# A change to a kernel

A Trainium2 kernel in raw Bass. Each change is traced through the code before it is run; then its result is given, and at the end why.

## The inputs

From the reference program:

~~~python
kernel_name = 'mk_flamingo_gated_d4_seqx_r8_2bd6b6'
~~~

The reference program's inputs, by name, type and shape:

~~~text
x: float32 [4, 512, 128]
ctx_1024: float32 [4, 77, 128]
mask_1x1xSxS2_ik0: int32 [1, 1, 512, 77]
g_xattn: float32 [4]
g_ffn: float32 [4]
L0_xattn_Wq: float32 [1024, 128]
L0_xattn_Wk: float32 [1024, 128]
L0_xattn_Wv: float32 [1024, 128]
L0_xattn_Wu: float32 [128, 1024]
L0_xattn_bu: float32 [128]
L0_xattn_qn_w: float32 [64]
L0_xattn_qn_b: float32 [64]
L0_xattn_kn_w: float32 [64]
L0_xattn_kn_b: float32 [64]
L0_ffn_W1: float32 [128, 512]
L0_ffn_b1: float32 [512]
L0_ffn_W2: float32 [512, 128]
L0_ffn_b2: float32 [128]
L1_xattn_gamma_media: float32 [128]
L1_xattn_beta_media: float32 [128]
L1_xattn_gamma_lat: float32 [128]
L1_xattn_beta_lat: float32 [128]
L1_xattn_Wq: float32 [128, 1024]
L1_xattn_bq: float32 [1024]
L1_xattn_Wkv: float32 [128, 2048]
L1_xattn_bkv: float32 [2048]
L1_xattn_Wo: float32 [1024, 128]
L1_xattn_bo: float32 [128]
L1_ffn_gate_w: float32 [128, 8]
L1_ffn_fc_w: float32 [8, 128, 512]
L1_ffn_proj_w: float32 [8, 512, 128]
L2_xattn_Wq: float32 [128, 128]
L2_xattn_Wkv: float32 [256, 128]
L2_xattn_Wo: float32 [128, 128]
L2_ffn_cn_w1: float32 [128, 128]
L2_ffn_cn_b1: float32 [128]
L2_ffn_cn_w2: float32 [128, 64]
L2_ffn_cn_b2: float32 [64]
L2_ffn_cn_w3: float32 [64, 32]
L2_ffn_cn_b3: float32 [32]
L2_ffn_cn_w4: float32 [32, 1]
L2_ffn_cn_b4: float32 [1]
L2_ffn_gc_w1: float32 [128, 64]
L2_ffn_gc_b1: float32 [64]
L2_ffn_gc_w2: float32 [64, 32]
L2_ffn_gc_b2: float32 [32]
L2_ffn_gc_w3: float32 [32, 1]
L2_ffn_gc_b3: float32 [1]
L2_ffn_adaptive_range: float32 [1]
L3_xattn_wq_w: float32 [128, 128]
L3_xattn_wq_b: float32 [128]
L3_xattn_wk_w: float32 [128, 128]
L3_xattn_wk_b: float32 [128]
L3_xattn_wv_w: float32 [128, 128]
L3_xattn_wv_b: float32 [128]
L3_xattn_wo_w: float32 [128, 128]
L3_xattn_wo_b: float32 [128]
L3_ffn_Wr: float32 [128, 8]
L3_ffn_br: float32 [8]
L3_ffn_W1: float32 [8, 128, 512]
L3_ffn_b1: float32 [8, 512]
L3_ffn_W2: float32 [8, 512, 128]
L3_ffn_b2: float32 [8, 128]
~~~

## The kernel

This version passes the check below. Parts that the changes do not touch are left out, as marked.

~~~python
from contextlib import ExitStack
import numpy as np
import concourse.bass as bass
from concourse import mybir
B, L, D = 4, 512, 128
PAIRS, NS = 2, 2
NT = L // 128
KEYS = 77
CHUNKS = 5
ROWS8 = 8 * KEYS
H0, DH0 = 16, 64
H1 = 8
E, FT = 8, 4
PC = 8
EPS = 1e-5
# ... lines 16 to 20 left out
AX = mybir.AxisListType.X
# ... lines 22 to 36 left out
    at, out = 0, {}
# ... lines 38 to 47 left out
    def mark(self, *event):
        self.n += 1
        assert event not in self.seen
        self.seen[event] = self.n
        return self.sem, 1
    def at(self, *event):
        return self.value(self.order.get(event, 1) + self.credit)
# ... lines 55 to 58 left out
TILES0 = [(s, k) for s in range(NS) for k in (4, 0, 1, 2, 3)]
# ... lines 60 to 65 left out
def schedule():
    big, turn, gen = Rotor(S0, S1), Rotor(T0, T1), Rotor(G0, G1)
    wide = Rotor(S0, S1, T0, T1)
    st = []
    def do(kind, *args):
        st.append((kind, args))
    def norm_stats(l, s):
        do("norm_stats", l, s)
    def norm_apply(l, s):
        if l == 2:
            do("norm_again", l, s)
        do("norm_apply", l, s)
    def norm(l, s):
        norm_stats(l, s)
        norm_apply(l, s)
    def norm_turn(l, s):
        do("norm_turn", l, s, gen())
    def gates(l, s, *parts):
        for part in parts or range(3):
            do("gates", l, s, part)
    def hidden(l, s, e, *fs):
        for f in fs or range(FT):
            do("hidden", l, s, e, f, wide())
    def choosing(l, s):
        return {2: (lambda: norm_turn(l, s),), 3: (lambda: do("logits", l, s, gen()), lambda: gates(l, s, 0)),
                4: (lambda: gates(l, s, 1),), 5: (lambda: gates(l, s, 2),)}
    def small_attention(l, before={}):
        units = [(s, hf, t) for s in range(NS) for t in range(NT) for hf in range(2)]
        n, late, slots = len(units), 5 if l == 0 else 6, {}
        for k in range(n + late):
# ... lines 96 to 106 left out
            if k == 8 + late:
                norm_stats(l + 1, 0)
            if k == 9 + late:
                norm_apply(l + 1, 0)
            if k >= 6 and k % 2 == 0 and l:
                s, _, t = units[k - 5]
                do("turn_heads", l, s, t, gen())
            if k > late and (k - late) % 2:
                s, _, t = units[k - late]
                do("project_tile", l, s, t, gen())
            if 4 <= k < n + 4:
                do("mix_values", l, *units[k - 4], k - 4, gen())
# ... lines 119 to 125 stand in the diff
        do("repeat_context", s)
    norm(0, 0)
    for s in range(NS):
        do("clear_keys0", s)
    def values0(s):
# ... lines 131 to 133 left out
    tiles = TILES0
    for n in range(len(tiles) + 2):
# ... lines 136 to 138 left out
        if n == 0:
            norm_turn(0, 0)
        if n == 3:
            norm_stats(0, 1)
        if n == 4:
            norm_apply(0, 1)
        if n == 5:
            norm_turn(0, 1)
# ... lines 147 to 154 left out
            do("head_root", *tiles[n])
        before = slot
    for s in range(NS):
        do("media_norm", s)
    small_attention(0, {1: (lambda: values0(1),),
# ... lines 160 to 167 stand in the diff
    def values1(s):
        return [("values1", s, c, h) for c in (4, 0, 1, 2, 3) for h in range(2)]
    def heads1(s, h):
        do("queries1", s, h, gen())
        do("keys1", s, h, gen())
    units = [(s, h, t) for s in range(NS) for h in range(H1) for t in range(NT)]
    n, half = len(units), H1 * NT
    norm_turn(2, 0)
    for step in values1(0):
        do(*step, gen())
    do("ffn_out", 1, gen())
    heads1(0, 0)
    for k in range(n + 6):
# ... lines 181 to 183 left out
        if k == 3:
            norm_stats(2, 1)
        if k == 4:
            norm_apply(2, 1)
        if k == half // 4:
            norm_turn(2, 1)
        if 0 <= k - half // 4 - 4 < 10:
            do(*values1(1)[k - half // 4 - 4], gen())
        for s in range(NS):
            if 0 <= k - half * (s + 1) - 4 < NT:
                do("project_tile", 2, s, k - half * (s + 1) - 4, gen())
        if k == half + 9:
            norm_stats(3, 0)
        if k == half + 10:
            norm_apply(3, 0)
        if 4 <= k < n + 4:
            do("mix_values1", *units[k - 4], k - 4, gen())
# ... lines 201 to 205 left out
        if k == half + 12:
            norm_turn(3, 0)
        if k == half + 13:
            do("logits", 3, 0, gen())
        if 0 <= k - half - 14 < 3:
            gates(3, 0, k - half - 14)
        if n < k < n + 5:
            hidden(3, 0, (k - n - 1) // 2, *((0, 1), (2, 3))[(k - n - 1) % 2])
    for t in range(2, NT):
        do("project_tile", 2, 1, t, gen())
    norm(3, 1)
    def moe(l, s, between={}):
        for e in range(E + 1):
            if e < E and (s or e > 1):
                hidden(l, s, e)
            for step in between.get(e, ()):
                step()
            if e == 2 and l == 7:
                do("gate_bias", s, gen())
            if e:
                do("expert_out", l, s, e - 1, gen())
    moe(3, 0, choosing(3, 1))
    norm(4, 0)
    for s in range(NS):
        do("sum_columns", s)
    moe(3, 1, {2: (lambda: norm_turn(4, 0),), 3: (lambda: do("project_heads", 4, 0, gen(), turn(), turn(), big()),)})
# ... lines 232 to 255 stand in the diff
                do("cycle_out", 0, gen())
                norm_stats(6, 0)
            else:
                norm_apply(6, 0)
        if n >= late:
            cycle(1, n - late)
            if n - late < 4:
                do("global_net", 1, n - late, gen() if n - late < 3 else None)
        if n == 18:
            norm_turn(6, 0)
        if n == 19:
# ... lines 267 to 277 stand in the diff
def program(nc, dram, known):
    steps = schedule()
    it = [0]
    signals = {}
    with ExitStack() as ctx:
        def sb(name, shape, dt=F32):
            return ctx.enter_context(nc.sbuf_tensor(name, shape, dt))
        def signal(name, order=None, credit=0):
            signals[name] = Signal(ctx.enter_context(nc.semaphore(name)), known, it, name, order, credit)
            return signals[name]
        W = {}
        group_of = {}
        group_tiles = {}
        for gname, parts in W_GROUPS:
            cols, total = columns(parts)
            group_tiles[gname] = sb("w_" + gname, [128, total])
            for name, (a, n) in cols.items():
                W[name] = group_tiles[gname][:, a:a + n]
                group_of[name] = gname
        vcols, nv = columns(VECS)
        vec = sb("vec", [128, nv])
        rcols, nr = columns(ROWS)
        rows = sb("rows", [E, nr])
        def V(name, i=0, p=128):
            a = vcols[name][0] + i
            return vec[0:p, a:a + 1]
        def R(name, p=1):
            a, n = rcols[name]
            return rows[0:p, a:a + n]
        ident = W["ident"]
# ... lines 308 to 313 stand in the diff
        scaled = sb("scaled", [128, 16])
        gates_t = sb("gates_t", [128, 8])
        x = sb("x", [128, NS, NT, 128])
        ctxT = sb("ctxT", [128, NS * KEYS])
        ctx_again = sb("ctx_again", [128, NS, 128 * CHUNKS])
        ctx_rows = sb("ctx_rows", [KEYS, NS, 128])
        xn = sb("xn", [128, NS, NT, 128])
        xnT = sb("xnT", [128, NS, L])
        stat = sb("stat", [128, NS, NT, 6])
        mv = sb("mv", [128, NS, NT, 2])
        ve = sb("ve", [128, NS, 2, NT])
        rs = sb("rs", [128, NS, 3, NT])
        mstat = sb("mstat", [KEYS, NS, 6])
        mmv = sb("mmv", [KEYS, NS, 4])
        mn = sb("mn", [KEYS, NS, 128])
        mnT = sb("mnT", [128, NS, KEYS])
        hn = sb("hn", [128, 5, 16])
        arenaA = sb("arenaA", [128, 5120])
        arenaB = sb("arenaB", [128, 5 * L])
        arenaD = sb("arenaD", [128, 5120])
        arenaC = sb("arenaC", [128, 8 * L])
        probs = sb("probs", [128, 4464])
        nmax = sb("nmax", [128, 4, 8])
        rsum = sb("rsum", [128, 4, 2, 8])
        qh = sb("qh", [128, 2, L])
        kh = sb("kh", [128, 2, L])
        kmedia = sb("kmedia", [128, NS, H1, KEYS])
        gt = sb("gt", [128, NS, 8, NT * E])
        gl = sb("gl", [128, NS, 8])
        psum = ctx.enter_context(nc.psum_tensor("psum", [128, 8 * 512], F32))
        qT0 = [a[:, 0:4096].rearrange("p (m q) -> p m q", m=8) for a in (arenaA, moe)]
        sq = arenaC[:, 0:1024]
        qn = arenaC[:, 1024:3072].rearrange("p (i n) -> p i n", i=2)
        rot, cur = [qh, kh], kh
        W["fc"], W["pj"] = moe[:, 0:4096], moe[:, 4096:8192]
        own_head = W["own_head"].rearrange("p (c h) -> p c h", h=8)
        own_pair = [W["own_head"].rearrange("p (m n) -> p m n", n=10)[:, :, 8 * d:8 * d + 2] for d in range(2)]
# ... lines 351 to 364 left out
        net = arenaA[:, 0:8 * L].rearrange("p (i q) -> p i q", i=8)
        unit_probs = [probs[:, i * 616:(i + 1) * 616] for i in range(4)]
        row_probs = [probs[:, i * 589:(i + 1) * 589] for i in range(4)]
        def slot(i, cols=None, p=128, at=0, p0=0):
            base = 1024 * i if i < 2 else 2048 + 512 * (i - 2)
            cols = cols if cols is not None else (1024 if i < 2 else 512)
            return psum[p0:p0 + p, base + at:base + at + cols]
# ... lines 372 to 386 left out
        filled = [signal(f"filled_{i}") for i in range(6)]
        free = [signal(f"free_{i}", order=f"filled_{i}", credit=1) for i in range(6)]
        dve_step = signal("dve_step")
        stats_ready = signal("stats_ready")
        var_ready = signal("var_ready")
        rstd_ready = signal("rstd_ready")
        xn_ready = signal("xn_ready")
        mvar_ready = signal("mvar_ready")
# ... lines 395 to 401 stand in the diff
        probs_ready = signal("probs_ready")
        probs1_ready = signal("probs1_ready")
        nmax_ready = signal("nmax_ready")
        kbd0_clear = signal("kbd0_clear")
# ... lines 406 to 413 left out
        coup_ready = signal("coup_ready")
# ... lines 415 to 419 left out
        def reader_did(*event):
            for i in range(6):
                if event in known[f"filled_{i}"]:
                    return free[i].at(*event)
            return free[0].at(*event)
# ... lines 425 to 432 left out
        def _(sp):
# ... lines 434 to 440 left out
            def pair_moves(pair, last):
# ... lines 442 to 444 left out
                sp.wait_ge(*reader_did("out", 3, 1, E - 1))
# ... lines 446 to 449 left out
                for s in range(NS):
                    sp.wait_ge(*reader_did("out", 7, s, E - 1))
# ... lines 452 to 469 left out
        def _(pe):
# ... lines 471 to 474 left out
            def read(i, *event):
                if event not in known[f"filled_{i}"]:
                    pe.wait_ge(*reader_did(*event))
            def mm(out, lhsT, rhs, start=True, stop=True):
                return nc.tensor.matmul(out, lhsT, rhs, start=start, stop=stop)
            def tr(out, in_, p):
                return nc.tensor.transpose(out, in_, ident[0:p, 0:p])
            def norm_turn(l, s, i):
                pe.wait_ge(*xn_ready.at(l, s))
                take(i)
                for t in range(NT):
                    last = tr(slot(i, 128, at=128 * t), xn[:, s, t, :], 128)
                last.then_inc(*filled[i].mark("norm", l, s))
# ... lines 488 to 516 left out
            def scores(l, s, hf, t, i):
                if l == 0:
                    read(i, "tq", s, 3, 1)
                else:
                    pe.wait_ge(*(rotated.at(l, s) if l == 4 else reader_did("q", l, s)))
# ... lines 522 to 564 left out
            def project_rows(out, l, s, t):
                w, n, bias = {0: ("wu0", 8, "bu"), 2: ("wo1", 8, "bo1"), 4: ("wo2", 1, None), 6: ("wo3", 1, "bo3")}[l]
# ... lines 567 to 577 left out
            def hidden(l, s, e, f, i):
                w = {1: "f0a", 3: "fc", 7: "fc"}[l]
                if l == 1:
                    need(pe, w)
                elif e == 0 and f == 0:
                    pe.wait_ge(loaded_moe.sem, it[0] * 32 + (16 if l == 3 else 32))
                read(i, "norm", l, s)
                take(i)
                c = 512 * e + 128 * f
                mm(slot(i, L), W[w][:, c:c + 128], xnT[:, s, :]).then_inc(*filled[i].mark("hid", l, s, e, f))
# ... lines 588 to 608 left out
            def values1(s, c, h, i):
# ... lines 610 to 613 left out
                mm(slot(i, 512, p), lhs, W["wv1"][:, 512 * h:512 * h + 512]).then_inc(*filled[i].mark("v1", s, c, h))
# ... lines 615 to 622 left out
            def queries1(s, h, i):
                take(i)
                mm(slot(i, L), W["wq1"][:, 128 * h:128 * h + 128], xnT[:, s, :]).then_inc(*filled[i].mark("q1", s, h))
            def keys1(s, h, i):
                take(i)
                mm(slot(i, L), W["wk1"][:, 128 * h:128 * h + 128], xnT[:, s, :]).then_inc(*filled[i].mark("k1", s, h))
            def scores1(s, h, t, i):
# ... lines 630 to 634 left out
                mm(slot(i, KEYS, at=512), q, kmedia[:, s, h, :]).then_inc(*filled[i].mark("s1", s, h, t))
# ... lines 636 to 652 left out
            def logits(l, s, i):
# ... lines 654 to 657 left out
                for t in range(NT):
                    last = mm(slot(i, E, at=E * t), xnT[:, s, t * 128:(t + 1) * 128], W[w], stop=l == 3)
                    if l == 7:
                        last = mm(slot(i, E, at=E * t), ones[:, :], R("br3"), start=False)
                last.then_inc(*filled[i].mark("logits", l, s))
            def gate_bias(s, i):
# ... lines 664 to 668 left out
                read(i, "gT", s)
                take(i)
                for t in range(NT):
                    last = mm(slot(i, 128, at=128 * t), gT[:, t * 128:(t + 1) * 128], R("b2_3", E))
                last.then_inc(*filled[i].mark("gb", s))
            def project_heads(l, s, i, j, k, n):
# ... lines 675 to 677 left out
                read(i, "norm", l, s)
                take(i)
                last = mm(slot(i, KEYS), W[wk], cT)
                if l == 4:
                    last = mm(slot(i, KEYS, at=KEYS), W[wkr], cT)
                last.then_inc(*filled[i].mark("kv", l, s))
                take(j)
                mm(slot(j, L), W[wq], xnT[:, s, :]).then_inc(*filled[j].mark("q", l, s))
                if l == 4:
                    take(k)
                    mm(slot(k, L), W[wqr], xnT[:, s, :]).then_inc(*filled[k].mark("qr", l, s))
                take(n)
                for c in range(CHUNKS):
                    last = mm(slot(n, 128, at=128 * c), ctx_again[:, s, 128 * c:128 * (c + 1)], W[wv], stop=l == 4)
                    if l == 6:
                        last = mm(slot(n, 128, at=128 * c), ones[:, :], R("vb3"), start=False)
                last.then_inc(*filled[n].mark("val", l, s))
            def global_net(s, part, i):
                if part == 3:
                    return
                if part == 0:
                    pe.wait_ge(*mean_ready.at(s))
                else:
                    read(i, "g", s, part - 1)
                take(i)
# ... lines 703 to 728 stand in the diff
                last.then_inc(*filled[i].mark("cyo", s))
            parts = dict(norm_turn=norm_turn, values0=values0, queries0=queries0, turn_queries=turn_queries,
                         scores=scores, turn_probs=turn_probs, mix_values=mix_values, project_tile=project_tile, turn_heads=turn_heads,
                         hidden=hidden, ffn_out=ffn_out, expert_out=expert_out, media_turn=media_turn,
                         values1=values1, media_keys1=media_keys1, queries1=queries1, keys1=keys1,
                         scores1=scores1, turn_probs1=turn_probs1, mix_values1=mix_values1, logits=logits,
                         gate_bias=gate_bias, project_heads=project_heads, global_net=global_net,
                         cycle=cycle, cycle_out=cycle_out)
# ... lines 737 to 746 left out
        def _(act):
            def f(out, in_, func, **kw):
                return nc.scalar.activation(out, in_, func, **kw)
            def norm_turn(l, s, i):
                act.wait_ge(*filled[i].at("norm", l, s))
                if l == 2:
                    last = f(xnT[:, s, :], slot(i, L), ACT.Identity, scale=V("gl"), bias=V("bl"))
                else:
                    last = f(xnT[:, s, :], slot(i, L), ACT.Copy)
                last.then_inc(*free[i].mark("norm", l, s))
# ... lines 757 to 759 left out
                c = ctxT[:, s * KEYS:(s + 1) * KEYS]
                f(ctx_again[:, s, 0:ROWS8].rearrange("p (h k) -> p h k", h=8), c.unsqueeze(1).broadcast_to([128, 8, KEYS]),
                  ACT.Copy)
                f(ctx_again[:, s, ROWS8:], c[:, 0:128 * CHUNKS - ROWS8], ACT.Copy).then_inc(*context_set.mark(s))
            def head_norm(s, k, i):
# ... lines 765 to 778 stand in the diff
                act.wait_ge(*filled[i].at("tq", s, k, h))
                src = slot(i).rearrange("p (m c) -> p m c", m=4)[:, :, 0:p] if k < 4 else \
                    slot(i)[:, :].rearrange("p (m c) -> p m c", m=4)[:, :, 0:KEYS]
                if k == 4:
                    act.wait_ge(*kbd0_clear.at(s))
                    for r in range(2):
                        half, a, b = slice(64 * r, 64 * r + 64), vcols["kw"][0], vcols["kb"][0]
                        last = f(kbd0[s][half, 4 * h:4 * h + 4, r, :], src[half, :, :], ACT.Identity,
                                 scale=vec[half, a:a + 1], bias=vec[half, b:b + 1])
                else:
                    last = f(qT0[s][:, 4 * h:4 * h + 4, k * 128:(k + 1) * 128], src, ACT.Identity,
                             scale=scaled[:, 0:1], bias=scaled[:, 1:2])
                last.then_inc(*free[i].mark("tq", s, k, h))
            def exp(l, s, hf, t, i, k):
                if by_head(l, k):
                    act.wait_ge(*unit_max.at(l, s, hf, t))
                    for h in range(8):
                        last = f(unit_probs[k % 4][:, KEYS * h:KEYS * (h + 1)], slot(i, KEYS, at=512 * (h // 4) + KEYS * (h % 4)),
                                 ACT.Exp, bias=nmax[:, k % 4, h:h + 1])
                    last.then_inc(*free[i].mark("sc", l, s, hf, t))
                    return
                act.wait_ge(*reader_did("sc", l, s, hf, t))
                f(unit_probs[k % 4], unit_probs[k % 4], ACT.Exp).then_inc(*exp_ready.mark(l, s, hf, t))
            def turn_probs(l, s, hf, t, k, r, i):
                act.wait_ge(*filled[i].at("tp", l, s, hf, t, r))
                out, src = (pT[k % 4][:, 0:4, :].rearrange("p c q -> p (c q)"), slot(i)) if r == 0 else \
                    (pT[k % 4][0:ROWS8 - 512, 4, :], slot(i, 128, ROWS8 - 512))
                f(out, src, ACT.Copy).then_inc(*free[i].mark("tp", l, s, hf, t, r))
# ... lines 807 to 815 left out
            def hidden(l, s, e, fi, i):
                act.wait_ge(*filled[i].at("hid", l, s, e, fi))
                kw = {1: dict(func=ACT.Relu, bias=V("b1_0", fi)), 3: dict(func=ACT.Gelu),
                      7: dict(func=ACT.Relu, bias=V("b1_3", 4 * e + fi))}[l]
                func = kw.pop("func")
                f((hid_after if (l, s) == (1, 1) else hid[:, (e + s) % 2])[:, fi, :], slot(i, L), func, **kw).then_inc(*free[i].mark("hid", l, s, e, fi))
            def media_turn(s, i):
                act.wait_ge(*filled[i].at("media", s))
                f(mnT[:, s, :], slot(i, KEYS), ACT.Identity, scale=V("gm"), bias=V("bm"))\
# ... lines 825 to 831 left out
            def media_keys1(s, h, i):
                act.wait_ge(*filled[i].at("km1", s, h))
                for m in range(4):
                    last = f(kmedia[:, s, 4 * h + m, :], slot(i, KEYS, at=KEYS * m), ACT.Identity,
                             bias=V("bk1", 4 * h + m))
                last.then_inc(*free[i].mark("km1", s, h))
            def queries1(s, h, i):
                act.wait_ge(*filled[i].at("q1", s, h))
                f(qh[:, h % 2, :], slot(i, L), ACT.Identity, scale=float(128 ** -0.5), bias=scaled[:, 2 + h:3 + h])\
                    .then_inc(*free[i].mark("q1", s, h))
            def softmax1(s, h, t, k, i):
                act.wait_ge(*nmax_ready.at(s, h, t))
                f(row_probs[k % 4], slot(i, 589), ACT.Exp, bias=nmax[:, k % 4, 0:1], accum_out=rsum[:, k % 4, 0, 0:1])\
                    .then_inc(*free[i].mark("s1", s, h, t))
            def turn_probs1(s, h, t, k, r, i):
                act.wait_ge(*filled[i].at("tp1", s, h, t, r))
                out, src = (pT[k % 4][:, 0:4, :].rearrange("p c q -> p (c q)"), slot(i)) if r == 0 else \
                    (pT[k % 4][0:KEYS, 4, :], slot(i, 128, KEYS))
                f(out, src, ACT.Copy).then_inc(*free[i].mark("tp1", s, h, t, r))
            def gates(l, s, part):
                if part:
                    return
                act.wait_ge(*reader_did("logits", l, s))
                f(gt[:, s, 1, :], gt[:, s, 0, :], ACT.Exp).then_inc(*gate_exp.mark(l, s))
            def global_net(s, part, i):
                if part == 3:
                    return
                act.wait_ge(*filled[i].at("g", s, part))
                if part < 2:
                    p, b = ((64, "gb1"), (32, "gb2"))[part]
                    last = f(gl[0:p, s, part + 1:part + 2], slot(i, 1, p), ACT.Gelu, bias=V(b, p=p))
# ... lines 863 to 879 stand in the diff
                         values1=values1, media_keys1=media_keys1, queries1=queries1, softmax1=softmax1,
                         turn_probs1=turn_probs1, gates=gates, global_net=global_net, cycle=cycle)
            def load(*groups):
                for g in groups:
                    act.dma_start(group_tiles[g][:], dram["w_" + g]).then_inc(loaded[g].sem, 16)
# ... lines 885 to 888 left out
            f(gates_t[:, :], vec[:, a:a + 8], ACT.Tanh).then_inc(gates_tanh.sem, 1)
# ... lines 890 to 897 left out
        def _(pool):
            def norm_stats(l, s, again=False):
                pool.wait_ge(*var_ready.at(l, s, again))
                nc.gpsimd.tensor_tensor(rs[:, s, int(again), :], ve[:, s, int(again), :], half_power[:, 0:NT], ALU.pow)\
                    .then_inc(*rstd_ready.mark(l, s, again))
            def norm_again(l, s):
                norm_stats(l, s, True)
# ... lines 905 to 908 left out
            def project_heads(l, s, i, j, k, n):
                need(pool, "block")
                pool.wait_ge(*reader_did("kv", l, s))
                nc.gpsimd.tensor_tensor(kbd[s], rot[s][:, 1, 0:KEYS].unsqueeze(1).broadcast_to([128, 16, KEYS]),
                                        W["block"].unsqueeze(2).broadcast_to([128, 16, KEYS]), ALU.mult)\
# ... lines 914 to 938 left out
        def _(dve):
            auto = [0]
            def link(ins):
                auto[0] += 1
                ins.then_inc(*dve_step.mark("link", auto[0]))
                dve.wait_ge(*dve_step.at("link", auto[0]))
            v = nc.vector
            def norm_stats(l, s):
                if l == 0:
                    dve.wait_ge(loaded_x[s].sem, it[0] * 16 + 16)
                if l % 2:
                    dve.wait_ge(*stats_ready.at(l, s, NT - 1))
                else:
                    for t in range(NT):
                        last = v.bn_stats(stat[:, s, t, :], x[:, s, t, :])
                    link(last)
                dve.sem_inc(held_dve.sem, 1)
                for t in range(NT):
                    last = v.bn_aggr(mv[:, s, t, :], stat[:, s, t, :])
                link(last)
                v.tensor_scalar(ve[:, s, 0, :], mv[:, s, :, 1], EPS, None, ALU.add)\
                    .then_inc(*var_ready.mark(l, s, False))
            def norm_again(l, s):
                dve.wait_ge(*rstd_ready.at(l, s, False))
                link(v.tensor_tensor(rs[:, s, 2, :], rs[:, s, 0, :], rs[:, s, 0, :], ALU.mult))
                link(v.tensor_tensor(rs[:, s, 2, :], rs[:, s, 2, :], mv[:, s, :, 1], ALU.mult))
                v.tensor_scalar(ve[:, s, 1, :], rs[:, s, 2, :], EPS, None, ALU.add)\
                    .then_inc(*var_ready.mark(l, s, True))
            def norm_apply(l, s):
                r = 0
                dve.wait_ge(*rstd_ready.at(l, s, l == 2))
                if l == 2:
                    link(v.tensor_tensor(rs[:, s, 2, :], rs[:, s, 0, :], rs[:, s, 1, :], ALU.mult))
                    r = 2
                for t in range(NT):
                    last = v.tensor_scalar(xn[:, s, t, :], x[:, s, t, :], mv[:, s, t, 0:1], rs[:, s, r, t:t + 1],
                                           ALU.subtract, ALU.mult)
                last.then_inc(*xn_ready.mark(l, s))
            def media_norm(s):
                if s == 0:
                    dve.wait_ge(loaded_ctx.sem, it[0] * 32 + 32)
                link(v.bn_stats(mstat[:, s, :], ctx_rows[:, s, :]))
                dve.sem_inc(held_dve.sem, 1)
                link(v.bn_aggr(mmv[:, s, 0:2], mstat[:, s, :]))
                v.tensor_scalar(mmv[:, s, 2:3], mmv[:, s, 1:2], EPS, None, ALU.add).then_inc(*mvar_ready.mark(s))
                dve.wait_ge(*mrstd_ready.at(s))
                v.tensor_scalar(mn[:, s, :], ctx_rows[:, s, :], mmv[:, s, 0:1], mmv[:, s, 3:4],
                                ALU.subtract, ALU.mult).then_inc(*mn_ready.mark(s))
            def values0(s, h, i):
                dve.wait_ge(*filled[i].at("v0", s, h))
                src = slot(i).rearrange("p (m d r c) -> p m d r c", m=4, d=2, r=2)
                for d in range(2):
                    last = v.tensor_tensor(v0[s][:, h, :, d, :, :], src[:, :, d, :, :],
                                           own_pair[d].unsqueeze(3).broadcast_to([128, 4, 2, DH0]), ALU.mult)
                last.then_inc(*free[i].mark("v0", s, h))
# ... lines 994 to 1002 stand in the diff
                if n >= 2:
                    dve.wait_ge(*tensor_did("tq", *TILES0[n - 2], 1))
                link(v.reciprocal(hn[0:p, 2 + 2 * (n % 2), :], hn[0:p, 2 + 2 * (n % 2), :]))
                v.tensor_tensor(qn[0:p, n % 2, :].rearrange("p (h d) -> p h d", h=16),
                                slot(i, 1024, p).rearrange("p (h d) -> p h d", h=16),
                                hn[0:p, 2 + 2 * (n % 2), :].unsqueeze(2).broadcast_to([p, 16, DH0]), ALU.mult)\
                    .then_inc(*free[i].mark("q0", s, k))
            def less_max(l, s, hf, t, i, k):
                dve.wait_ge(*filled[i].at("sc", l, s, hf, t))
                sc = scores_of(i).rearrange("p r (j k) -> p r j k", j=4)
                if l == 6:
# ... lines 1014 to 1019 left out
                    link(last)
                v.tensor_reduce(nmax[:, k % 4, :], sc, AX, ALU.max, negate=True).then_inc(*unit_max.mark(l, s, hf, t))
                if not by_head(l, k):
                    dve.wait_ge(*unit_max.at(l, s, hf, t))
                    nm = nmax[:, k % 4, :].rearrange("p (r j) -> p r j", r=2).unsqueeze(3).broadcast_to([128, 2, 4, KEYS])
                    v.tensor_tensor(unit_probs[k % 4].rearrange("p (r j k) -> p r j k", r=2, j=4), sc, nm, ALU.add)\
                        .then_inc(*free[i].mark("sc", l, s, hf, t))
            def normalise(l, s, hf, t, k):
                dve.wait_ge(*exp_ready.at(l, s, hf, t))
                link(v.tensor_reduce(rsum[:, k % 4, 0, :], unit_probs[k % 4].rearrange("p (h k) -> p h k", h=8),
                                     AX, ALU.add))
                v.reciprocal(rsum[:, k % 4, 1, :], rsum[:, k % 4, 0, :]).then_inc(*rsum_ready.mark(l, s, hf, t))
            def mix_values(l, s, hf, t, k, i):
# ... lines 1033 to 1035 left out
                link(v.reciprocal(rsum[:, k % 4, 1, :], slot(i, 8, at=64)))
                v.tensor_tensor(xn[:, s, t, 64 * hf:64 * hf + 64].rearrange("p (h d) -> p h d", h=8),
                                slot(i, 64).rearrange("p (h d) -> p h d", h=8),
                                rsum[:, k % 4, 1, :].unsqueeze(2).broadcast_to([128, 8, 8]), ALU.mult)\
# ... lines 1040 to 1072 left out
            def keys1(s, h, i):
                dve.wait_ge(*filled[i].at("k1", s, h))
                v.tensor_scalar(kh[:, h % 2, :], slot(i, L), V("bk1", h), None, ALU.add).then_inc(*free[i].mark("k1", s, h))
            def softmax1(s, h, t, k, i):
                dve.wait_ge(*filled[i].at("s1", s, h, t))
                v.tensor_reduce(nmax[:, k % 4, 0:1], slot(i, 589), AX, ALU.max, negate=True).then_inc(*nmax_ready.mark(s, h, t))
                if k:
                    scale_row(k - 1)
            def scale_row(k):
                s, h, t = k // (H1 * NT), k // NT % H1, k % NT
                dve.wait_ge(*reader_did("s1", s, h, t))
# ... lines 1084 to 1092 left out
            def logits(l, s, i):
                dve.wait_ge(*filled[i].at("logits", l, s))
# ... lines 1095 to 1097 left out
                v.tensor_tensor(gt[:, s, 0, :].rearrange("p (t e) -> p t e", t=NT), lg,
                                mx.unsqueeze(2).broadcast_to([128, NT, E]), ALU.add).then_inc(*free[i].mark("logits", l, s))
            def gates(l, s, part):
                te = "p (t e) -> p t e"
                p3 = gt[:, s, 3, :].rearrange(te, t=NT)
                by_j = gt[:, s, 3, :].rearrange(te, t=NT).unsqueeze(2).broadcast_to([128, NT, E, E])
                by_e = gt[:, s, 3, :].rearrange(te, t=NT).unsqueeze(3).broadcast_to([128, NT, E, E])
                c = [cmp[:, n, :].rearrange("p (t e j) -> p t e j", t=NT, e=E) for n in range(3)]
                rank = gt[:, s, 4, :].rearrange(te, t=NT)
                tmp = gt[:, s, 5, :].rearrange(te, t=NT)
                out = gt[:, s, 7, :].rearrange(te, t=NT)
                one = gt[:, s, 2, 0:NT]
                if part == 0:
                    need(dve, "before")
                    dve.wait_ge(*gate_exp.at(l, s))
                    link(v.tensor_reduce(one, gt[:, s, 1, :].rearrange(te, t=NT), AX, ALU.add))
                    link(v.reciprocal(gt[:, s, 2, NT:2 * NT], one))
                    link(v.tensor_tensor(p3, gt[:, s, 1, :].rearrange(te, t=NT),
                                         gt[:, s, 2, NT:2 * NT].unsqueeze(2).broadcast_to([128, NT, E]), ALU.mult))
                elif part == 1:
                    v.tensor_tensor(c[0], by_j, by_e, ALU.is_gt)
                    link(v.tensor_tensor(c[1], by_j, by_e, ALU.is_equal))
                    tri = W["before"].rearrange("p (e j) -> p e j", e=E).unsqueeze(1).broadcast_to([128, NT, E, E])
                    link(v.tensor_tensor(c[1], c[1], tri, ALU.mult))
                    link(v.tensor_tensor(c[0], c[0], c[1], ALU.add))
                else:
                    link(v.tensor_reduce(rank, c[0], AX, ALU.add))
                    if l == 3:
                        link(v.scalar_tensor_tensor(tmp, rank, 2.0, p3, ALU.is_lt, ALU.mult))
                        link(v.tensor_reduce(one, tmp, AX, ALU.add))
                        link(v.reciprocal(gt[:, s, 2, NT:2 * NT], one))
                        link(v.scalar_tensor_tensor(out, tmp, gates_t[:, l:l + 1],
                                                    gt[:, s, 2, NT:2 * NT].unsqueeze(2).broadcast_to([128, NT, E]),
                                                    ALU.mult, ALU.mult))
                    else:
                        link(v.tensor_tensor(c[2], c[0], by_j, ALU.mult))
                        link(v.tensor_reduce(tmp, c[2], AX, ALU.add))
                        link(v.tensor_tensor(tmp, tmp, p3, ALU.add))
                        link(v.tensor_scalar(tmp, tmp, 0.8, None, ALU.is_lt))
                        link(v.tensor_scalar(rank, rank, 1.0, None, ALU.is_lt))
                        link(v.tensor_tensor(tmp, tmp, rank, ALU.max))
                        v.scalar_tensor_tensor(out, tmp, gates_t[:, l:l + 1], p3, ALU.mult, ALU.mult)\
                            .then_inc(*gate_ready.mark(l, s))
                        dve.wait_ge(*gate_ready.at(l, s))
            def gate_bias(s, i):
# ... lines 1143 to 1146 left out
                v.tensor_tensor(xs, slot(i, L), xs, ALU.add).then_inc(*free[i].mark("gb", s))
                dve.wait_ge(*free[i].at("gb", s))
            def project_heads(l, s, i, j, k, n):
# ... lines 1150 to 1152 left out
                if l == 4:
                    v.tensor_tensor(kk, slot(i, KEYS), W["cos"][:, 0:KEYS], ALU.mult)
                    link(v.tensor_tensor(rt[:, 1, 128:128 + KEYS], slot(i, KEYS, at=KEYS), W["sin"][:, 0:KEYS], ALU.mult))
                    v.tensor_tensor(kk, kk, rt[:, 1, 128:128 + KEYS], ALU.add).then_inc(*free[i].mark("kv", l, s))
                else:
                    v.tensor_scalar(kk, slot(i, KEYS), V("kb3"), None, ALU.add).then_inc(*free[i].mark("kv", l, s))
                dve.wait_ge(*filled[j].at("q", l, s))
                if l == 4:
                    v.tensor_tensor(rt[:, 0, :], slot(j, L), W["cos"], ALU.mult).then_inc(*free[j].mark("q", l, s))
# ... lines 1162 to 1164 left out
                    v.tensor_tensor(rt[:, 1, :], slot(k, L), W["sin"], ALU.mult).then_inc(*free[k].mark("qr", l, s))
                    dve.wait_ge(*free[k].at("qr", l, s))
                    v.tensor_tensor(rt[:, 0, :], rt[:, 0, :], rt[:, 1, :], ALU.add).then_inc(*rotated.mark(l, s))
                else:
                    v.tensor_scalar(rt[:, 0, :], slot(j, L), V("qb3"), float(8 ** -0.5), ALU.add, ALU.mult)\
                        .then_inc(*free[j].mark("q", l, s))
                dve.wait_ge(*filled[n].at("val", l, s))
                for g in range(2):
                    last = v.tensor_tensor(
# ... lines 1174 to 1176 left out
                        own_head.unsqueeze(3).broadcast_to([128, CHUNKS, 8, 8]), ALU.mult)
                last.then_inc(*free[n].mark("val", l, s))
            def global_net(s, part, i):
                if part == 0:
                    dve.wait_ge(*reader_did("norm", 5, s))
                    link(v.tensor_reduce(gl[:, s, 4:5], xnT[:, s, :], AX, ALU.add))
                    v.tensor_scalar(gl[:, s, 0:1], gl[:, s, 4:5], 1.0 / L, None, ALU.mult).then_inc(*mean_ready.mark(s))
# ... lines 1184 to 1198 stand in the diff
                         values1=values1, keys1=keys1, softmax1=softmax1,
                         mix_values1=mix_values1, logits=logits, gates=gates, gate_bias=gate_bias,
                         project_heads=project_heads, global_net=global_net, couple=couple)
# ... lines 1202 to 1207 stand in the diff
            dve.wait_ge(loaded_small.sem, 16 * NSMALL)
            v.tensor_scalar(mask[:], mask[:], 0, None, ALU.is_equal).then_inc(consts_ready.sem, 1)
            a = vcols["qw"][0]
            v.tensor_scalar(scaled[:, 0:2], vec[:, a:a + 2], 0.125, None, ALU.mult).then_inc(centred_small.sem, 1)
            a = vcols["bq1"][0]
            v.tensor_scalar(scaled[:, 2:10], vec[:, a:a + 8], float(128 ** -0.5), None, ALU.mult).then_inc(centred_small.sem, 1)
            v.tensor_scalar(scaled[:, 10:11], V("cb4"), 0.5, None, ALU.mult).then_inc(centred_small.sem, 1)
            v.tensor_scalar(scaled[:, 11:12], V("gb3"), 0.5, None, ALU.mult).then_inc(centred_small.sem, 1)
            v.tensor_scalar(scaled[:, 12:13], V("ar"), 0.7, None, ALU.mult).then_inc(centred_small.sem, 1)
            v.tensor_scalar(scaled[:, 13:14], V("ar"), 0.3, None, ALU.mult).then_inc(centred_small.sem, 1)
            dve.wait_ge(centred_small.sem, 6)
            dve.sem_inc(consts_ready.sem, 1)
            for n, w in enumerate(("wk0", "wq0")):
                need(dve, w)
                w3 = W[w].rearrange("p (h d) -> p h d", h=16)
                v.tensor_reduce(centre[:], w3, AX, ALU.add).then_inc(centring.sem, 1)
                dve.wait_ge(centring.sem, 3 * n + 1)
                v.tensor_scalar(centre[:], centre[:], -1.0 / DH0, None, ALU.mult).then_inc(centring.sem, 1)
                dve.wait_ge(centring.sem, 3 * n + 2)
                v.tensor_tensor(w3, w3, centre[:].unsqueeze(2).broadcast_to([128, 16, DH0]), ALU.add)\
# ... lines 1228 to 1243 left out
def kernel(**inputs):
# ... lines 1245 to 1270 left out
    before = _np.broadcast_to((_np.arange(8)[None, :] < _np.arange(8)[:, None]).astype(_np.float32).reshape(1, 64), (128, 64))
# ... lines 1272 to 1274 left out
    w = {
# ... lines 1276 to 1284 left out
        "cw4": padded(_np.tile(a["L2_ffn_cn_w4"], (1, 128))), "gw1": a["L2_ffn_gc_w1"], "gw2": padded(a["L2_ffn_gc_w2"]),
# ... lines 1286 to 1295 left out
    gates = _np.stack([a["g_xattn"], a["g_ffn"]], 1).reshape(-1)
# ... lines 1297 to 1309 left out
    at = columns(ROWS)[0]
# ... lines 1311 to 1337 left out
~~~

## The check

Each version is built for the chip and then run in the instruction-level simulator with its race detector on. The run must end, and the outputs must be finite and agree with the reference within bounds. A version can fail by a data race, a semaphore race, a deadlock, NaN or inf, wrong values, a read of memory that it has not written, or a refusal by the build. The simulator fills memory that was never written with NaN and refuses most reads of bytes that still belong to an earlier tile.

## Change 1, to the kernel above

~~~diff
--- before.py
+++ after.py
@@ -119,7 +119,6 @@
             if 3 <= k < n + 3:
                 for r in range(2):
                     do("turn_probs", l, *units[k - 3], k - 3, r, turn())
-        norm(l + 1, 1)
     def project(l, s):
         do("project", l, s, gen())
     for s in range(NS):
@@ -160,8 +159,9 @@
                         2: (lambda: do("media_turn", 0, gen()), lambda: do("media_turn", 1, gen())),
                         3: (lambda: do("media_keys1", 0, 0, gen()), lambda: do("media_keys1", 0, 1, gen())),
                         4: (lambda: do("media_keys1", 1, 0, gen()), lambda: do("media_keys1", 1, 1, gen())),
-                        15: (lambda: norm_turn(1, 0),), 17: (lambda: hidden(1, 0, 0, 0, 1),),
+                        15: (lambda: norm_turn(1, 0),), 16: (lambda: hidden(1, 0, 0, 0),), 17: (lambda: hidden(1, 0, 0, 1),),
                         18: (lambda: hidden(1, 0, 0, 2),), 19: (lambda: hidden(1, 0, 0, 3),), 20: (lambda: do("ffn_out", 0, gen()),)})
+    norm(1, 1)
     norm(2, 0)
     norm_turn(1, 1)
     hidden(1, 1, 0)
@@ -232,24 +232,29 @@
     twists = {}
     def cycle(s, n):
         c, stage = n // 5, n % 5
-        if stage == 3:
+        if stage == 4:
             twists[s] = gen()
-            do("cycle", s, c, 4, twists[s])
-        if stage < 4:
-            do("cycle", s, c, stage, wide())
-        else:
-            do("couple", s, c, twists[s])
+            do("cycle", s, c, 4, 0, twists[s])
+        for half in range(2):
+            if stage < 4:
+                do("cycle", s, c, stage, half, wide())
+            else:
+                do("couple", s, c, half, twists[s])
     small_attention(4, {1: (lambda: norm_stats(4, 1),), 2: (lambda: norm_apply(4, 1),), 4: (lambda: norm_turn(4, 1),),
                         5: (lambda: do("project_heads", 4, 1, gen(), gen(), turn(), big()),),
-                        17: (lambda: norm_turn(5, 0),), 18: (lambda: cycle(0, 0), lambda: do("global_net", 0, 0, gen())),
-                        19: (lambda: cycle(0, 1), lambda: do("global_net", 0, 1, gen())),
-                        20: (lambda: cycle(0, 2), lambda: do("global_net", 0, 2, gen())),
-                        21: (lambda: do("global_net", 0, 3, None), lambda: cycle(0, 3))})
+                        16: (lambda: norm_turn(5, 0),), 17: (lambda: cycle(0, 0), lambda: do("global_net", 0, 0, gen())),
+                        18: (lambda: cycle(0, 1), lambda: do("global_net", 0, 1, gen())),
+                        19: (lambda: cycle(0, 2), lambda: do("global_net", 0, 2, gen())),
+                        20: (lambda: do("global_net", 0, 3, None), lambda: cycle(0, 3))})
     late = 7
     for n in range(4, 15 + late):
         if n < 15:
             cycle(0, n)
+        if n == 4:
+            norm_stats(5, 1)
         if n == 5:
+            norm_apply(5, 1)
+        if n == 6:
             norm_turn(5, 1)
         if n in (15, 16):
             if n == 15:
@@ -267,11 +272,12 @@
             do("project_heads", 6, 0, gen(), turn(), turn(), big())
     small_attention(6, {0: (lambda: do("cycle_out", 1, gen()),), 1: (lambda: norm_stats(6, 1),),
                         2: (lambda: norm_apply(6, 1),), 4: (lambda: norm_turn(6, 1),), 5: (lambda: do("project_heads", 6, 1, gen(), gen(), turn(), big()),),
-                        17: (lambda: norm_turn(7, 0), lambda: do("logits", 7, 0, gen())),
-                        18: (lambda: gates(7, 0, 0), lambda: hidden(7, 0, 0, 0, 1)),
-                        19: (lambda: gates(7, 0, 1), lambda: hidden(7, 0, 0, 2, 3)),
-                        20: (lambda: gates(7, 0, 2), lambda: hidden(7, 0, 1, 0, 1)),
-                        21: (lambda: hidden(7, 0, 1, 2, 3),)})
+                        16: (lambda: norm_turn(7, 0),), 17: (lambda: hidden(7, 0, 0, 0, 1), lambda: do("logits", 7, 0, gen())),
+                        18: (lambda: gates(7, 0, 0), lambda: hidden(7, 0, 0, 2)),
+                        19: (lambda: gates(7, 0, 1), lambda: hidden(7, 0, 0, 3), lambda: hidden(7, 0, 1, 0)),
+                        20: (lambda: gates(7, 0, 2), lambda: hidden(7, 0, 1, 1, 2)),
+                        21: (lambda: hidden(7, 0, 1, 3),)})
+    norm(7, 1)
     moe(7, 0, choosing(7, 1))
     moe(7, 1)
     return st
@@ -308,6 +314,7 @@
         ones = sb("ones", [1, 128])
         half_power = sb("half_power", [128, 16])
         low = sb("low", [128, 1])
+        eps = sb("eps", [128, 1])
         mask = sb("mask", [128, NT * KEYS], I32)
         moe = sb("moe", [128, 8192])
         centre = sb("centre", [128, 16])
@@ -395,7 +402,7 @@
         mrstd_ready = signal("mrstd_ready")
         mn_ready = signal("mn_ready")
         squares = signal("squares")
-        hvar_ready = signal("hvar_ready")
+        hsum_ready = signal("hsum_ready")
         hroot_ready = signal("hroot_ready")
         exp_ready = signal("exp_ready")
         rsum_ready = signal("rsum_ready")
@@ -703,26 +710,24 @@
                 pe.sem_inc(held_pe.sem, 1)
                 lhs, p, q = ((W["gw1"], 128, 64), (W["gw2"], 64, 32), (W["gw3"], 32, 128))[part]
                 mm(slot(i, 1, q), lhs[0:p, :], gl[0:p, s, part:part + 1]).then_inc(*filled[i].mark("g", s, part))
-            def cycle(s, c, stage, i):
-                src = xnT[:, s, :] if c == 0 else cur[:, s, :]
+            def cycle(s, c, stage, half, i):
+                src, q = (xnT if c == 0 else cur)[:, s, :], slice(256 * half, 256 * half + 256)
                 if stage == 0 and c:
-                    pe.wait_ge(*coup_ready.at(s, c - 1))
+                    pe.wait_ge(*coup_ready.at(s, c - 1, half))
+                if stage == 0 and not c:
+                    read(i, "norm", 5, s)
                 if stage in (1, 2, 3):
-                    read(i, "cy", s, c, stage - 1)
+                    read(i, "cy", s, c, stage - 1, half)
                 take(i)
                 if stage == 0:
-                    last = mm(slot(i, L), W["cw1"], src)
-                elif stage == 1:
-                    last = mm(slot(i, L), W["cw2"], net[:, 4 * s, :])
-                elif stage == 2:
-                    last = mm(slot(i, L), W["cw3"], net[:, 4 * s + 1, :])
-                elif stage == 3:
-                    last = mm(slot(i, L), W["cw4"], net[:, 4 * s + 2, :])
-                else:
+                    last = mm(slot(i, 256), W["cw1"], src[:, q])
+                elif stage == 4:
                     last = mm(slot(i, L), W["twist"], src)
-                last.then_inc(*filled[i].mark("cy", s, c, stage))
+                else:
+                    last = mm(slot(i, 256), W[("cw2", "cw3", "cw4")[stage - 1]], net[:, 4 * s + stage - 1, q])
+                last.then_inc(*filled[i].mark("cy", s, c, stage, half))
             def cycle_out(s, i):
-                pe.wait_ge(*coup_ready.at(s, 2))
+                pe.wait_ge(*coup_ready.at(s, 2, 1))
                 take(i)
                 for t in range(NT):
                     last = tr(slot(i, 128, at=128 * t), cur[:, s, t * 128:(t + 1) * 128], 128)
@@ -765,14 +770,14 @@
                 p = KEYS if k == 4 else 128
                 act.wait_ge(*filled[i].at("q0", s, k))
                 if prev_sq[0] is not None:
-                    act.wait_ge(*hvar_ready.at(*prev_sq[0]))
+                    act.wait_ge(*hsum_ready.at(*prev_sq[0]))
                 prev_sq[0] = (s, k)
                 f(sq[0:p, :], slot(i, 1024, p), ACT.Square).then_inc(*squares.mark(s, k))
             def head_root(s, k):
                 p = KEYS if k == 4 else 128
-                act.wait_ge(*hvar_ready.at(s, k))
+                act.wait_ge(*hsum_ready.at(s, k))
                 n = TILES0.index((s, k)) % 2
-                f(hn[0:p, 2 + 2 * n, :], hn[0:p, 1 + 2 * n, :], ACT.Sqrt).then_inc(*hroot_ready.mark(s, k))
+                f(hn[0:p, 2 + 2 * n, :], hn[0:p, 1 + 2 * n, :], ACT.Sqrt, scale=1.0 / DH0, bias=eps[0:p, :]).then_inc(*hroot_ready.mark(s, k))
             prev_sq = [None]
             def turn_queries(s, k, n, h, i):
                 p = KEYS if k == 4 else 128
@@ -863,17 +868,18 @@
                 else:
                     last = f(gl[:, s, 3:4], slot(i, 1), ACT.Tanh, scale=0.5, bias=scaled[:, 11:12])
                 last.then_inc(*free[i].mark("g", s, part))
-            def cycle(s, c, stage, i):
+            def cycle(s, c, stage, half, i):
                 if stage == 4:
                     return
-                act.wait_ge(*filled[i].at("cy", s, c, stage))
+                q = slice(256 * half, 256 * half + 256)
+                act.wait_ge(*filled[i].at("cy", s, c, stage, half))
                 if stage == 3 and c:
-                    act.wait_ge(*coup_ready.at(s, c - 1))
+                    act.wait_ge(*coup_ready.at(s, c - 1, half))
                 if stage < 3:
-                    last = f(net[:, 4 * s + stage, :], slot(i, L), ACT.Gelu, bias=V(("cb1", "cb2", "cb3")[stage]))
-                else:
-                    last = f(net[:, 4 * s + 3, :], slot(i, L), ACT.Tanh, scale=0.5, bias=scaled[:, 10:11])
-                last.then_inc(*free[i].mark("cy", s, c, stage))
+                    last = f(net[:, 4 * s + stage, q], slot(i, 256), ACT.Gelu, bias=V(("cb1", "cb2", "cb3")[stage]))
+                else:
+                    last = f(net[:, 4 * s + 3, q], slot(i, 256), ACT.Tanh, scale=0.5, bias=scaled[:, 10:11])
+                last.then_inc(*free[i].mark("cy", s, c, stage, half))
             parts = dict(norm_turn=norm_turn, repeat_context=repeat_context, head_norm=head_norm, head_root=head_root,
                          turn_queries=turn_queries, exp=exp,
                          turn_probs=turn_probs, mix_values=mix_values, turn_heads=turn_heads, hidden=hidden, media_turn=media_turn,
@@ -994,9 +1000,8 @@
             def head_norm(s, k, i):
                 p = KEYS if k == 4 else 128
                 dve.wait_ge(*squares.at(s, k))
-                link(v.tensor_reduce(hn[0:p, 0, :], sq[0:p, :].rearrange("p (h d) -> p h d", h=16), AX, ALU.add))
-                v.tensor_scalar(hn[0:p, 1 + 2 * (TILES0.index((s, k)) % 2), :], hn[0:p, 0, :], 1.0 / DH0, EPS, ALU.mult, ALU.add)\
-                    .then_inc(*hvar_ready.mark(s, k))
+                v.tensor_reduce(hn[0:p, 1 + 2 * (TILES0.index((s, k)) % 2), :],
+                                sq[0:p, :].rearrange("p (h d) -> p h d", h=16), AX, ALU.add).then_inc(*hsum_ready.mark(s, k))
             def head_scale(s, k, n, i):
                 p = KEYS if k == 4 else 128
                 dve.wait_ge(*hroot_ready.at(s, k))
@@ -1184,15 +1189,20 @@
                 if part == 3:
                     dve.wait_ge(*reader_did("g", s, 2))
                     link(v.tensor_scalar(gl[:, s, 5:6], gl[:, s, 3:4], scaled[:, 12:13], 0.1, ALU.mult, ALU.add))
-            def couple(s, c, i):
-                src = xnT[:, s, :] if c == 0 else cur[:, s, :]
-                th = net[:, 4 * s + 3, :]
-                dve.wait_ge(*reader_did("cy", s, c, 3))
+            def couple(s, c, half, i):
+                q = slice(256 * half, 256 * half + 256)
+                src = (xnT if c == 0 else cur)[:, s, q]
+                th = net[:, 4 * s + 3, q]
+                dve.wait_ge(*reader_did("cy", s, c, 3, half))
                 link(v.tensor_scalar(th, th, scaled[:, 13:14], gl[:, s, 5:6], ALU.mult, ALU.add))
-                dve.wait_ge(*filled[i].at("cy", s, c, 4))
-                v.tensor_tensor(th, slot(i, L), th, ALU.mult).then_inc(*free[i].mark("cy", s, c, 4))
-                dve.wait_ge(*free[i].at("cy", s, c, 4))
-                v.tensor_tensor(cur[:, s, :], src, th, ALU.add).then_inc(*coup_ready.mark(s, c))
+                dve.wait_ge(*filled[i].at("cy", s, c, 4, 0))
+                last = v.tensor_tensor(th, slot(i, 256, at=256 * half), th, ALU.mult)
+                if half == 0:
+                    link(last)
+                else:
+                    last.then_inc(*free[i].mark("cy", s, c, 4, 0))
+                    dve.wait_ge(*free[i].at("cy", s, c, 4, 0))
+                v.tensor_tensor(cur[:, s, q], src, th, ALU.add).then_inc(*coup_ready.mark(s, c, half))
             parts = dict(norm_stats=norm_stats, norm_again=norm_again, norm_apply=norm_apply, media_norm=media_norm,
                          values0=values0, head_norm=head_norm, head_scale=head_scale, less_max=less_max, normalise=normalise,
                          mix_values=mix_values, project_tile=project_tile, ffn_out=ffn_out, cycle_out=cycle_out, expert_out=expert_out,
@@ -1202,6 +1212,7 @@
             for i in range(6):
                 dve.sem_inc(free[i].sem, 1)
             v.memset(ones[:], 1.0).then_inc(consts_ready.sem, 1)
+            v.memset(eps[:], EPS)
             v.memset(low[:], NEG).then_inc(consts_ready.sem, 1)
             v.memset(v1[1][:, 4, :], 0.0)
             v.memset(arenaB[:], 0.0).then_inc(consts_ready.sem, 1)
~~~

### Trace

1. Hunks in order.
 - `norm(l + 1, 1)` leaves the tail of `small_attention`. `norm(1, 1)` and `norm(7, 1)` are placed after their calls, and `norm(5, 1)` is split over n = 4 and 5 of the cycle loop.
 - The `before` tables move hidden, `norm_turn`, cycle and logits steps, mostly one k earlier.
 - `cycle` and `couple` gain `half`. The twist goes from stage 3 to stage 4.
 - New tile `eps` [128, 1]. `hvar_ready` becomes `hsum_ready`.
 - PE, ACT and DVE bodies of `cycle`/`couple` work on 256 columns. `cycle_out` waits on `(s, 2, 1)`.
 - ACT `head_root` takes scale and bias. DVE `head_norm` keeps only the reduce.
 - A `v.memset(eps[:], EPS)` without an increment joins the prologue.

2. Does every second-sample norm still exist, once and before its turn? `small_attention` is called with l = 0, 4, 6.
 - `norm(1, 1)` directly follows call 0 and precedes `norm_turn(1, 1)`. `norm(7, 1)` directly follows call 6, before `moe(7, 0, choosing(7, 1))`. Both keep their old place.
 - For 5: stats at n = 4, apply at n = 5, turn at n = 6. The first consumer is `cycle(1, 0)` at n = late = 7, with `global_net(1, 0)` in the same trip.
 - The stats wait `stats_ready.at(5, 1, 3)` needs `project_tile(4, 1, 3)`. With late = 6 that is k = 21, since 21 - 6 = 15 is odd, and the loop ends at k = 21. It is scheduled earlier, so no engine waits on a later step of its own.

3. First-sample norms against the earlier turns. For l = 0, late = 5: tiles project at k = 6, 8, 10, 12, stats at 13, apply at 14, turn at 15. For l = 4 and 6: tiles at 7, 9, 11, 13, stats at 14, apply at 15, turn now at 16. The turn still follows the apply, and PE holds `pe.wait_ge(*xn_ready.at(l, s))`. ACT overwrites `xnT[:, 0, :]` only after `filled[i].at("norm", l, s)`. The Trainium skill's TensorE page says matmuls complete in program order, so earlier `queries0` and `project_heads` reads of `xnT` are over by then.

4. Are hidden tiles complete and unique? `mark` asserts uniqueness.
 - l = 1, s = 0: f = 0 at 16, 1 at 17, 2 at 18, 3 at 19, `ffn_out` at 20.
 - l = 7, s = 0: e = 0 gets 0,1 at 17, 2 at 18, 3 at 19. e = 1 gets 0 at 19, 1,2 at 20, 3 at 21. `moe` skips e < 2 for s = 0. Nothing is doubled or missing.
 - Logits at 17 precede `gates(7, 0, 0)` at 18.

5. Could the earlier wide slots deadlock? At k = 16 the hidden tile takes one of S0, S1, T0, T1. If it took the slot of score unit 15 while DVE reached that unit's `less_max`, which frees the slot, only after a step that waits for the hidden tile, PE and DVE would wait on each other. Only one tile is placed at 16. This is the first `wide()` call, and `Rotor(S0, S1, T0, T1)` presumably begins at S0. Sixteen units alternate S0 and S1. If unit 0 holds S0, unit 14 holds S0 and unit 15 S1, so k = 16 meets the older unit and k = 17 the newer. The lines giving the lag of `less_max` and the earlier `big()` calls (96 to 106, 131 to 133, 136 to 138) are left out. This is a residual risk, not a finding. The l = 4 and l = 6 uses begin at k = 17.

6. Cycle stage 0, PE. For c = 0, `read(i, "norm", 5, s)`: the norm sits in a G slot while i is a wide slot, so the wait on the ACT reader is issued. For c = 1 each half waits `coup_ready.at(s, 0, half)`. The rhs is `src[:, q]`, 128 by 256, output `slot(i, 256)`, within one bank.

7. Stages 1 to 3. `read(i, "cy", s, c, stage - 1, half)` asks for the ACT write of exactly the same columns q of `net[:, 4 * s + stage - 1, q]`. The tuple picks cw2, cw3, cw4 for stages 1, 2, 3 with net rows 0, 1, 2, as the removed code did. Does ACT overwrite net row 0 in cycle 1 while PE still reads cycle 0? ACT first waits for the new stage 0 matmul, which PE issued after that read; in-order completion settles it.

8. Row 3, the tanh. ACT at c = 1 waits `coup_ready.at(s, 0, half)`, incremented by the add that last reads `th` over the same half. The value feeding DVE is awaited through `reader_did("cy", s, c, 3, half)`.

9. The twist reads all of `cur[:, s, :]`. Can it run before half 1 was coupled? Both halves' stage 0 matmuls are earlier on PE, and they waited for both `coup_ready` events. Can DVE overwrite `cur` under it? `couple` waits `filled[i].at("cy", s, c, 4, 0)` before its add, and the stage 0 reads are earlier still. The two adds touch disjoint columns.

10. Twist slot accounting. Filled is marked once, `("cy", s, c, 4, 0)`. Half 0 links without freeing. Half 1 marks free with the same event, after DVE's second PSUM read. A take by a later G user waits for that. PSUM columns are `at=256 * half`: 0 to 255 and 256 to 511. One mark matches one free, so `order=f"filled_{i}"` counts stay aligned.

11. DVE read-after-write inside `couple`: the scale of `th` is linked, the product is linked or awaited through `free[i]`, then the add. `gl[:, s, 5:6]` comes from `global_net(s, 3)`: at k = 20 for s = 0 against couple at n = 4 afterward, and at n = 10 for s = 1 against couple at n = 11. Both hold.

12. `cur` is `kh`, which also holds rotated queries for sample 1 of layer 4. The first `couple(0, 0, ...)` waits a twist issued after all layer 4 scores, so those reads are complete. `cycle_out` waits `(s, 2, 1)`, the later of two in-order DVE adds, so half 0 is covered. Net lives in arenaA and is now written at k = 17; which other layer 4 views lie there is in left-out lines 351 to 364.

13. Head norm. The old value was sum/64 + EPS, then Sqrt. Now Sqrt takes scale 1/64 and bias EPS, and the skill's ScalarE page gives func(scale * in + bias): equal. The row `hn[0:p, 1 + 2n]` is written directly. The ACT root of two tiles ago precedes the square that DVE awaits, in ACT's FIFO. `sq` is released by `hsum_ready` on the reduce itself, which is its reader.

14. Who orders `eps` for ACT? DVE memsets it in the prologue before any `hsum_ready` increment. DVE is strict FIFO, and ACT waits that semaphore before `head_root`. The `consts_ready` count is unchanged as the memset adds no increment. Shape `eps[0:p, :]` is [p, 1], legal as a per-partition bias. `eps` holds four bytes per partition.

15. Weighing. No printed line yields a fault. The riskiest new access is the full-width twist read of `cur`, closed by `pe.wait_ge(*coup_ready.at(s, c - 1, half))` for both halves before it. What remains is the k = 16 slot turn and arena aliasing in unseen lines; the first would show as a deadlock. The forecast is a pass.

Verdict before the run: it passes the check (chance of passing: 85 in 100).

### Result

The version passed the check.

## Why change 1 passed

A near version failed with a data race:

~~~text
RaceCondition: Single-core race (core 0)
WRITE(xnT) without proper synchronization with prior op READ(xnT) which is PE instruction #2055, but this WRITE is only synchronized with PE instructions through #2052.
Prior Instruction I-4668 :  PE Matmult wait:S[free_2]>=R[PE_tmp_4659] out=[dt.float32@psum_set+2048:[[4096, 128], [1, 256]]] in=[dt.float32@xnT_set+512:[[1024, 128], [1, 256]], dt.float32@w_l2_set+768:[[2744, 128], [1, 128]]] start_tensor_calc=True stop_tensor_calc=True tile_size=(128, 128) tile_position=(0, 0)  update:S[filled_2]++1
[cut]
~~~

From that version to this one:

~~~diff
--- before.py
+++ after.py
@@ -715,4 +715,6 @@
                 if stage == 0 and c:
                     pe.wait_ge(*coup_ready.at(s, c - 1, half))
+                if stage == 0 and not c:
+                    read(i, "norm", 5, s)
                 if stage in (1, 2, 3):
                     read(i, "cy", s, c, stage - 1, half)
~~~

The weakest place is the first cycle matmul of each sample: it reads `xnT` as soon as ACT has evacuated the norm transposes. `take(i)` guards only the PSUM slot. The line that holds is `read(i, "norm", 5, s)` under `if stage == 0 and not c:`.

The near version lacks only that line and its `if`. Its message names PE #2055, a matmul into `psum` column 2048 (slot 2) reading 256 columns of `xnT` from 512: `cycle(1, 0)`, half 0. The later write is synchronized only through #2052.

The schedule fits this. At n = 6 `cycle(0, 6)` comes first, then the four transposes of `norm_turn(5, 1)`, likely ending at #2052. At n = 7 the two halves of `cycle(0, 7)` come next, then #2055. So the unordered WRITE is likely ACT's own `norm_turn(5, 1)` copy; the message does not name it.

The kernel before the change had no such wait either. There `norm_turn(5, 1)` stood at n = 5, before ACT's work for `cycle(0, 6)`, and `cycle(0, 7)` made PE wait for that work, so ACT's FIFO order covered the norm. Moving the turn to n = 6 removed this cover.

The deciding rule is the message's, for instructions of two different engines: a write must be synchronized with a prior read of the same bytes.

On a chip. No chip run of this version is shown, and a pass in the simulator leaves that open.

The trace in hindsight. The forecast was right. Step 6 decided it: it found that the norm wait is issued, but not that moving `norm_turn(5, 1)` to n = 6 made it necessary.

Step 9 is false in "The twist reads all of `cur[:, s, :]`": for c = 0, `src` is `xnT`, and the `coup_ready` wait is guarded by `c`. The trip at c = 0 rests on the norm wait. Step 15 repeats this in "closed by `pe.wait_ge(*coup_ready.at(s, c - 1, half))`", and ranks that read as riskiest where the near run points to the stage 0 read.

Step 5 guessed the rotor's start; steps 5 and 12 left doubts on left-out lines, and step 13 used a tile order from them. The pass settles these for the simulator only.

To carry over. When a step that produces an operand is moved later in a software pipeline, check whether its reader waited for it directly or only through another wait on the same engine's FIFO, and retrace that cover for the first trip of each sample.
